# Cross-attention with residual, then a block-rounded gated feed-forward layer

A Trainium2 kernel in raw Bass, and a series of changes to it. Each change is traced through the code, then its result is given.

Each engine has its own instruction stream, and every hand-over between streams is a named semaphore. The printed slices fix B = LT = 4, so there are RT = 16 row tiles, with RING = FIRST = 4, TAIL = 12 and LAST = 15. The `turn` passes run attention, round the weights in blocks of 32 and split them into high and low parts; `run_slots` then walks row tiles 4 to 15, forming the hidden values of row r while hidden row j = r - 4 is split, transposed by DMA and multiplied by the down weights. Hidden rows 0 to 11 are scaled and rounded in `W[1]` and split into `hidden_parts`, which lies in `W[2]`; rows 12 to 15 use `W[0]`, `W[1]`, `W[2]`, `W[0]` and are transposed by the Tensor engine. `result_of` multiplies the down product by `odown_of(j)` and adds it to the residual row.

## The inputs

The reference program's inputs, by name, type and shape:

~~~text
x: float32 [4, 512, 512]
ctx_1024: float32 [4, 512, 256]
L0_xattn_Wq: float32 [128, 256]
L0_xattn_bq: float32 [128]
L0_xattn_Wk: float32 [128, 256]
L0_xattn_bk: float32 [128]
L0_ffn_gate_w: float32 [2048, 512]
L0_ffn_up_w: float32 [2048, 512]
L0_ffn_down_w: float32 [512, 2048]
~~~

## The kernel

This version passes the check below. Parts that the changes do not touch are left out, as marked.

~~~python
from contextlib import ExitStack, contextmanager
import concourse.bass as bass
from concourse import mybir
F32 = mybir.dt.float32
BF16 = mybir.dt.bfloat16
F16 = mybir.dt.float16
I32 = mybir.dt.int32
ALU = mybir.AluOpType
ACT = mybir.ActivationFunctionType
AX = mybir.AxisListType
P = 128
BLOCK = 32
FP8_MAX = 448.0
TINY = 1e-30
LN_EPS = 1e-5
MAGIC = float(2 ** 20)
MAGIC_FLOOR = 1.5 * 2 ** 14
EXPONENT_BITS = 0x7F800000
X_SCALE = float(2 ** 10)
ROOM = 64.0
TURN_STEPS = 20
SLOT_STEPS = 15
def xattn_ffn(nc, x, ctxT, wqT, bq, wkT, bk, gate_w, up_w, down_w, ident, out):
    B, L, H = x.shape
    C = ctxT.shape[1]
    I = gate_w.shape[0]
    LT = L // P
    HT = H // P
    CT = C // P
    IT = I // P
    CH = I // 512
    RT = B * LT
    UNIT = 2048
    GROUPS = UNIT // 512
    RING = LT
# ... lines 36 to 42 left out
    x1_dram = nc.dram_tensor("x1_dram", (RT, P, H), F32, kind="Internal").ap()
    with ExitStack() as stack:
        def sb(name, shape, dt):
            return stack.enter_context(nc.sbuf_tensor(name, shape, dt))
        def bank(name):
            return stack.enter_context(nc.psum_tensor(name, [P, 512], F32))
        def sem(name):
            return stack.enter_context(nc.semaphore(name))
# ... lines 51 to 54 left out
        X = sb("X", [P, LT, H], F32)
        h = sb("h", [P, RING, UNIT], F32)
        W = [sb(f"W{k}", [P, UNIT], F32) for k in range(3)]
        absW = sb("absW", [P, UNIT], BF16)
        AT = sb("AT", [P, HT, 512], F32)
# ... lines 60 to 70 left out
        NB = UNIT // BLOCK
# ... lines 72 to 95 left out
        XB = H // BLOCK
# ... lines 97 to 104 left out
        XT = R1
# ... lines 106 to 116 left out
        G = [bank(f"G{i}") for i in range(4)]
        TB = [bank(f"TB{i}") for i in range(2)]
        AB = [bank(f"AB{i}") for i in range(2)]
# ... lines 120 to 149 left out
        wabs_ready = sem("wabs_ready")
        wabs_used = sem("wabs_used")
        wd_ready = sem("wd_ready")
        turned = sem("turned")
        hi_ready = sem("hi_ready")
        rest_ready = sem("rest_ready")
        lo_ready = sem("lo_ready")
        xs_ready = sem("xs_ready")
        xr_ready = sem("xr_ready")
        xnorm_ready = sem("xnorm_ready")
        xv_ready = sem("xv_ready")
        xabs_ready = sem("xabs_ready")
        xd_ready = sem("xd_ready")
        xhi_ready = sem("xhi_ready")
        xlo_ready = sem("xlo_ready")
        gate_ready = sem("gate_ready")
        unscale_ready = sem("unscale_ready")
        up_ready = sem("up_ready")
        silu_ready = sem("silu_ready")
        h_ready = sem("h_ready")
        hv_ready = sem("hv_ready")
        habs_ready = sem("habs_ready")
        hd_ready = sem("hd_ready")
        hhi_ready = sem("hhi_ready")
        hlo_ready = sem("hlo_ready")
        down_ready = sem("down_ready")
        down_taken = sem("down_taken")
        class Steps:
            def __init__(self, s):
                self.s, self.base, self.n, self.turn, self.each = s, 0, 0, 0, 0
            def done(self, instruction):
                instruction.then_inc(self.s, 1)
                self.n += 1
            @property
            def value(self):
                return self.turn * self.each + (self.base + self.n)
            def enter(self, turn, each):
                self.base, self.n, self.turn, self.each = self.base + self.n, 0, turn, each
            def leave(self, turns):
                assert self.n == self.each, (self.n, self.each)
                self.base, self.n, self.turn, self.each = self.base + turns * self.each, 0, 0, 0
        ROWS0 = 2
        def unit(b, k):
            return (0, 1, 3)[k] if isinstance(b, int) and b == 0 else 3 * b + (k + 1)
        UNITS = 3 * B + 1
        def rows0_half(half):
            return (rows0[:, half * UNIT // 2:(half + 1) * UNIT // 2], slice(half * NB // 2, (half + 1) * NB // 2))
        def group(u, g):
            return g % 2, 4 * u + g
        TAIL = RT - RING
        def unit_part(gu, dn, k, g, b):
            if k < 2:
                return gu[:, g, k, b, :]
            return dn[:, 4 * g:4 * g + 4, bass.ds(b * P, P)]
        FIRST, LAST = RING, RT - 1
        def run_slots(slot, fori):
            slot(FIRST, result=False)
            with fori(FIRST + 1, LAST) as r:
                slot(r)
            slot(LAST, last=True)
        def hidden_rows(j):
            return W[(0, 1, 2, 0)[j - TAIL] if isinstance(j, int) and j >= TAIL else 1][:, :]
        hidden_parts = W[2][:, :].bitcast(F16).rearrange("p (a n) -> p a n", a=2)
        def tail_unit(j):
            return UNITS + j - TAIL
        def down_bank(j):
            return AB[(j - TAIL + 1) % 2 if isinstance(j, int) and j >= TAIL else 0]
        def odown_of(j):
            return odown[:, j - TAIL + 1 if isinstance(j, int) and j >= TAIL else 0, :]
        block = stack.enter_context(nc.Block())
        @block.sync
        def _(sp):
            def load_unit(b, k):
                rows = (gate_rows, up_rows, down_rows)[k]
                dst = W[k][:, :] if k == 2 else W[k][:, :].rearrange("p (t n) -> p t n", n=H)
                sp.dma_start(dst, rows[b]).then_inc(w_in[k], 16)
            def store_rows(b):
                sp.wait_ge(xm_taken, LT * b + LT)
                rows = x1_dram[bass.ds(b * LT, LT)].rearrange("t p h -> p t h")
                sp.dma_start(rows, X[:, :, :]).then_inc(x1_written, 16)
# ... lines 230 to 255 left out
            sp.wait_ge(turned, group(unit(B - 1, 0), 4)[1])
            sp.dma_start(row_in, x1_dram[FIRST]).then_inc(row_loaded, 16)
            store_rows(B - 1)
            sp.wait_ge(x1_written, 16 * B)
            def turn_row():
                sp.dma_start_transpose(xr[:, :, :].rearrange("p a (t n) -> p (a t) n", n=P),
                                       x_parts.rearrange("p a n -> p (a n)")).then_inc(xr_in, 16)
            def load_row(r):
                sp.dma_start(row_in, x1_dram[r]).then_inc(row_loaded, 16)
            def load_residual(j):
                sp.dma_start(row_out, x1_dram[j]).then_inc(residual_loaded, 16)
            def turn_hidden():
                for part in range(2):
                    sp.dma_start_transpose(hT[:, part, :, :], hidden_parts[:, part, :]).then_inc(hT_in, 16)
            def store_out(j):
                sp.wait_ge(down_taken, j + 1)
                sp.dma_start(out_rows[j], row_out).then_inc(out_written, 16)
            def slot(r):
                if not isinstance(r, int) or r > FIRST:
                    store_out(r - (RING + 1))
                sp.wait_ge(hlo_ready, r - (RING - 1))
                if not isinstance(r, int) or r > FIRST:
                    sp.wait_ge(out_written, 16 * r - 16 * RING)
                load_residual(r - RING)
                turn_hidden()
                if not isinstance(r, int) or r < LAST:
                    sp.wait_ge(xlo_ready, r - (FIRST - 2))
                    sp.wait_ge(up_ready, 4 * r + 4)
                    if not isinstance(r, int) or r < LAST - 1:
                        load_row(r + 2)
                    turn_row()
            sp.wait_ge(xlo_ready, 1)
            load_row(FIRST + 1)
            turn_row()
            slot(FIRST)
            with sp.Fori(FIRST + 1, LAST - 1) as r:
                slot(r)
            slot(LAST - 1)
            slot(LAST)
            for j in range(TAIL - 1, RT):
                store_out(j)
                sp.wait_ge(out_written, 16 * (j + 1))
                if j + 1 < RT:
                    load_residual(j + 1)
        @block.gpsimd
        def _(pool):
            own = Steps(pool_step)
            def carry_wait(n):
                nc.gpsimd.tensor_tensor(pool_idle[:, n:n + 1], mhalf[:, 0:1], mhalf[:, 0:1], ALU.mult)
            def inverse_std(m, n, ready):
                own.done(nc.gpsimd.tensor_scalar(veps[:, 0:n], m[:, :, 1], LN_EPS, 1.0, ALU.add, ALU.mult))
                own.done(nc.gpsimd.tensor_scalar(nmean[:, 0:n], m[:, :, 0], -1.0, 0.0, ALU.mult, ALU.add))
                pool.wait_ge(pool_step, own.value)
                own.done(nc.gpsimd.tensor_tensor(rstd[:, 0:n], veps[:, 0:n], mhalf[:, 0:n], ALU.pow))
                pool.wait_ge(pool_step, own.value)
                nc.gpsimd.tensor_tensor(nmr[:, 0:n], nmean[:, 0:n], rstd[:, 0:n], ALU.mult).then_inc(ready, 1)
            def unit_max(b, k):
                pool.wait_ge(smax_ready, 3 * b + (k + 1))
                carry_wait(1 + k)
                nc.gpsimd.partition_all_reduce(umax[:, k:k + 1], smax[:, k:k + 1], P,
                                               bass.bass_isa.ReduceOp.max).then_inc(umax_ready, 1)
            own.done(nc.gpsimd.memset(mhalf[:, :], -0.5))
            pool.wait_ge(pool_step, own.value)
            unit_max(0, 0)
            pool.wait_ge(stats_ready, 1)
            inverse_std(mv, LT, rstd_ready)
            unit_max(0, 1)
            pool.wait_ge(stats_ready, 2)
            inverse_std(mv, LT, rstd_ready)
            unit_max(0, 2)
            with pool.Fori(1, B) as b:
                own.enter(b - 1, 3)
                unit_max(b, 0)
                pool.wait_ge(stats_ready, b + 2)
                carry_wait(0)
                inverse_std(mv, LT, rstd_ready)
                unit_max(b, 1)
                unit_max(b, 2)
                own.leave(B - 1)
            with pool.Fori(0, RT - FIRST) as n:
                own.enter(n, 3)
                pool.wait_ge(xs_ready, n + 1)
                carry_wait(0)
                inverse_std(xmv[:, :].unsqueeze(1), 1, xr_ready)
                own.leave(RT - FIRST)
        @block.tensor
        def _(pe):
            def turn4(dst, tiles):
                for j, t in enumerate(tiles):
                    last = pe.matmul(dst[:, j * P:(j + 1) * P], t, idf[:, :], is_transpose=True,
                                     start=(j == 0), stop=(j == 3))
                return last
            def turn_group(u, g, tiles):
                which, n = group(u, g)
                if not isinstance(n, int) or n >= 2:
                    pe.wait_ge(lo_ready, n - 1)
                turn4(TB[which], tiles).then_inc(turned, 1)
            def subtract_hi(u, g, hi):
                which, n = group(u, g)
                pe.wait_ge(hi_ready, n + 1)
                pe.matmul(TB[which][:, :], neg_id[:, :], hi, start=False, stop=True,
                          skip_group_check=True).then_inc(rest_ready, 1)
            def half_products(pair, g, xhi, xlo, chunk):
                dst = G[2 * pair + g]
                m = 0
                for j in range(HT):
                    for a, w in ((xhi, gu_hi), (xhi, gu_lo), (xlo, gu_hi)):
                        last = pe.matmul(dst[:, :], a[:, j * P:(j + 1) * P], w[:, j, g, chunk, :],
                                         start=(m == 0), stop=(m == 3 * HT - 1))
                        m += 1
                last.then_inc((gate_ready, up_ready)[g], 1)
            def turn_unit(b, k):
                u = unit(b, k)
                pe.wait_ge(wd_ready, 3 * b + (k + 1))
                for pair in range(GROUPS // 2):
                    for g in (2 * pair, 2 * pair + 1):
                        if k < 2:
                            tiles = [W[k][:, t * H + g * P:t * H + (g + 1) * P] for t in range(4)]
                        else:
                            tiles = [W[k][:, (4 * g + t) * P:(4 * g + t + 1) * P] for t in range(4)]
                        turn_group(u, g, tiles)
# ... lines 377 to 380 left out
            def turn(b, attention=True, products=True):
                taken = 14 * b
                nothing = iter(())
                def half(r, g):
                    if products:
                        if r == 0 and g == 0:
                            pe.wait_ge(lo_ready, group(3 * b - 1, 4)[1])
                        if g == 0:
                            pe.wait_ge(h_ready, LT * b + (r - LT + 1))
                        half_products(r % 2, g, xT_hi[:, r, :], xT_lo[:, r, :], b - 1)
                def attend(step, *args):
                    if attention:
                        step(*args)
                def project(i):
                    w = (wq_sb, wk_sb)[i]
                    pe.wait_ge(ctx_in, 16 * b + 16)
                    if not isinstance(b, int):
                        pe.wait_ge(xm_taken, LT * b + (i - 1))
                    for t in range(CT):
                        last = pe.matmul(AB[i][:, :], w[:, t, :], ctx_sb[:, t, :], start=(t == 0), stop=(t == CT - 1))
                    last.then_inc(att_ready, 1)
                def energies(nt):
                    pe.wait_ge(att_taken, taken + max(nt + 1, 2))
                    pe.matmul(AB[nt % 2][:, :], qT[:, nt * P:(nt + 1) * P], kT,
                              start=True, stop=True).then_inc(energy_ready, 1)
                def turn_probs(nt):
                    pe.wait_ge(att_taken, taken + (nt + 7))
                    pe.wait_ge(probs_ready, LT * b + (nt + 1))
                    turn4(AB[nt % 2], [probs[:, nt, j * P:(j + 1) * P] for j in range(HT)]).then_inc(att_ready, 1)
                def turn_rows(lt):
                    if lt < 2:
                        pe.wait_ge(att_taken, taken + (lt + 5))
                    else:
                        pe.wait_ge(xm_taken, LT * b + (lt - 1))
                    pe.wait_ge(xn_ready, LT * b + (lt + 1))
                    turn4(AB[lt % 2], [xn[:, lt % 2, j * P:(j + 1) * P] for j in range(HT)]).then_inc(att_ready, 1)
                def attend_rows(lt, tiles=range(HT)):
                    if tiles[0] == 0:
                        pe.wait_ge(att_taken, taken + max(lt + 11, 12))
                    for j in tiles:
                        last = pe.matmul(AB[lt % 2][:, :], XT[:, lt % 2, j * P:(j + 1) * P], AT[:, j, :],
                                         start=(j == 0), stop=(j == HT - 1))
                    if tiles[-1] == HT - 1:
                        last.then_inc(xm_ready, 1)
                down = turn_unit(b - 1, 2) if products else nothing
                gate, up = (turn_unit(b, 0), turn_unit(b, 1)) if attention else (nothing, nothing)
# ... lines 427 to 488 left out
            def down_pass(j, g, passes):
                for k in range(4 * g, 4 * g + 4):
                    for a, w in passes:
                        last = pe.matmul(down_bank(j)[:, :], hT[:, a, k, :], (dn_hi, dn_lo)[w][:, k, :],
                                         start=(k == 0 and a == 0 and w == 0), stop=(k == IT - 1 and a == 1))
                if g == 3 and (1, 0) in passes:
                    last.then_inc(down_ready, 1)
            def slot(r, result=True, last=False):
                j = r - RING
                def products(c):
                    pe.wait_ge(h_ready, 4 * r + (c + 1))
                    half_products(c % 2, 0, xr[:, 0, :], xr[:, 1, :], c)
                    half_products(c % 2, 1, xr[:, 0, :], xr[:, 1, :], c)
                pe.wait_ge(xr_in, 16 * r - 16 * (FIRST - 1))
                for c in range(4):
                    products(c)
                pe.wait_ge(hT_in, 32 * j + 32)
                if result:
                    pe.wait_ge(down_taken, j)
                for g in range(GROUPS):
                    down_pass(j, g, ((0, 0), (0, 1), (1, 0)))
            run_slots(slot, pe.Fori)
            groups = [(j, g) for j in range(TAIL, RT) for g in range(GROUPS)]
            def hi_of(g):
                return hT[:, 0, 4 * g:4 * g + 4, :]
            def turn_next(j, g):
                if g == 0:
                    pe.wait_ge(hd_ready, j + 1)
                hw = hidden_rows(j)
                turn_group(tail_unit(j), g, [hw[:, (4 * g + t) * P:(4 * g + t + 1) * P] for t in range(4)])
# ... lines 519 to 533 left out
        def _(act):
            def take(dst, src, ready, count, signal, func=ACT.Copy, **kw):
                act.wait_ge(ready, count)
                nc.scalar.activation(dst, src, func, **kw).then_inc(signal, 1)
            def split_unit(u, dst, as_tiles=False, at_once=2):
                for first in range(0, GROUPS, at_once):
                    for part, ready, signal in ((0, turned, hi_ready), (1, rest_ready, lo_ready)):
                        for g in range(first, first + at_once):
                            which, n = group(u, g)
                            src = TB[which][:, :]
                            if as_tiles:
                                src = src.rearrange("p (j n) -> p j n", n=P)
                            take(dst(part, g), src, ready, n + 1, signal)
                        yield
            def split_weight(b, k):
                def dst(part, g):
                    return unit_part((gu_hi, gu_lo)[part], (dn_hi, dn_lo)[part], k, g, b)
                return split_unit(unit(b, k), dst, as_tiles=(k == 2))
            def unit_abs(b, k):
                if not isinstance(b, int) or b > 0 or k > 0:
                    act.wait_ge(wabs_used, 3 * b + k)
                act.wait_ge(wv_ready, 3 * b + (k + 1))
                nc.scalar.activation(absW[:, :], W[k][:, :], ACT.Abs, scale=MAGIC).then_inc(wabs_ready, 1)
            def silu_of(n, pair, factor):
                act.wait_ge(gate_ready, n + 1)
                nc.scalar.activation(silu[:, pair, :], G[2 * pair][:, :], ACT.Silu,
                                     scale=factor).then_inc(silu_ready, 1)
            def turn(b, attention=True, products=True):
                def silu_tile(r):
                    if products:
                        if r == 0:
                            act.wait_ge(unscale_ready, b)
                        silu_of(LT * b + (r - LT), r % 2, now_unscale[:, 0:1])
                def take_projection(i):
                    take((qT, kT)[i], AB[i][:, :], att_ready, 10 * b + (i + 1), att_taken,
                         func=ACT.Identity, bias=(bq_sb, bk_sb)[i][:, 0:1])
                def exponentials(nt):
                    act.wait_ge(nmax_ready, LT * b + (nt + 1))
                    nc.scalar.activation(probs[:, nt, :], AB[nt % 2][:, :], ACT.Exp, bias=nmax[:, nt:nt + 1],
                                         accum_out=esum[:, nt:nt + 1]).then_inc(att_taken, 1)
                def take_probs(nt):
                    take(AT[:, :, nt * P:(nt + 1) * P], AB[nt % 2][:, :].rearrange("p (j n) -> p j n", n=P),
                         att_ready, 10 * b + (nt + 5), att_taken)
                def normalize(lt):
                    if lt == 0:
                        act.wait_ge(rstd_ready, b + 1 if isinstance(b, int) and b == 0 else b + 2)
                    nc.scalar.activation(xn[:, lt % 2, :], X[:, lt, :], ACT.Identity,
                                         scale=rstd[:, lt:lt + 1], bias=nmr[:, lt:lt + 1]).then_inc(xn_ready, 1)
                def take_rows(lt):
                    take(XT[:, lt % 2, :], AB[lt % 2][:, :], att_ready, 10 * b + (lt + (3 if lt < 2 else 7)), att_taken)
# ... lines 584 to 652 left out
            def normalize_rows0():
                act.wait_ge(rstd_ready, 2)
                for lt in range(LT):
                    nc.scalar.activation(rows0[:, lt * H:(lt + 1) * H], X[:, lt, :], ACT.Identity,
                                         scale=rstd[:, lt:lt + 1], bias=nmr[:, lt:lt + 1]).then_inc(rows0_ready, 1)
            def rows0_absolutes(half):
                act.wait_ge(wabs_used, 2)
                act.wait_ge(rows0_v, half + 1)
                nc.scalar.activation(absW[:, half * UNIT // 2:(half + 1) * UNIT // 2], rows0_half(half)[0],
                                     ACT.Abs, scale=MAGIC).then_inc(rows0_abs, 1)
            act.wait_ge(consts_in, 80)
            act.wait_ge(x_in, 16)
            turn(0, products=False)
            rows0_absolutes(1)
            for _ in split_unit(ROWS0, lambda part, t: (xT_hi, xT_lo)[part][:, t, :]):
                pass
            act.wait_ge(rows0_d, 2)
            unit_abs(0, 2)
            with act.Fori(1, B) as b:
                turn(b)
            def normalize_row(r):
                act.wait_ge(xr_ready, r - (FIRST - 1))
                nc.scalar.activation(xw, row_in, ACT.Identity,
                                     scale=rstd[:, 0:1], bias=nmr[:, 0:1]).then_inc(xnorm_ready, 1)
            def row_abs(r):
                act.wait_ge(xv_ready, r - (FIRST - 1))
                nc.scalar.activation(absX, xw, ACT.Abs, scale=MAGIC).then_inc(xabs_ready, 1)
            def row_hi(r):
                act.wait_ge(xd_ready, r - (FIRST - 1))
                nc.scalar.activation(x_parts[:, 0, :], xw, ACT.Copy).then_inc(xhi_ready, 1)
            def hidden_abs(j):
                act.wait_ge(hv_ready, j + 1)
                nc.scalar.activation(absW[:, :], hidden_rows(j), ACT.Abs, scale=MAGIC).then_inc(habs_ready, 1)
            turn(B, attention=False)
            def hidden_hi(j):
                act.wait_ge(hd_ready, j + 1)
                if not isinstance(j, int) or j > 0:
                    act.wait_ge(hT_in, 32 * j)
                nc.scalar.activation(hidden_parts[:, 0, :], hidden_rows(j), ACT.Copy).then_inc(hhi_ready, 1)
            def slot(r, result=True, last=False):
                j = r - RING
                if result:
                    hidden_abs(j)
                silu_of(4 * r, 0, unscale[:, 0, 0:1])
                hidden_hi(j)
                silu_of(4 * r + 1, 1, unscale[:, 0, 1:2])
                if last:
                    hidden_abs(TAIL)
                else:
                    normalize_row(r + 1)
                silu_of(4 * r + 2, 0, unscale[:, 0, 2:3])
                if not last:
                    row_abs(r + 1)
                    row_hi(r + 1)
                silu_of(4 * r + 3, 1, unscale[:, 0, 3:4])
            run_slots(slot, act.Fori)
            for j in range(TAIL, RT):
                def dst(part, g):
                    return hT[:, part, 4 * g:4 * g + 4, :]
                split = split_unit(tail_unit(j), dst, as_tiles=True, at_once=1)
                for step, _ in enumerate(split):
                    if step == (0, 0, 1, -1)[j - TAIL]:
                        hidden_abs(j + 1)
        @block.vector
        def _(dve):
            own = Steps(dve_step)
            def carry_wait():
                dve.tensor_copy(dve_idle[:, :], bq_sb[:, :])
            def then(instruction):
                own.done(instruction)
                dve.wait_ge(dve_step, own.value)
            def blocks(t):
                return t.rearrange("p (b k) -> p b k", k=BLOCK)
            def each_block(s):
                return s.unsqueeze(2).broadcast_to([P, s.shape[1], BLOCK])
            def block_scales(src, am, sc):
                then(dve.tensor_reduce(am, blocks(src), AX.X, ALU.max, apply_absolute_value=True))
                then(dve.tensor_scalar(sc, am, 1.0 / FP8_MAX, TINY, ALU.mult, ALU.max))
            def power_of_two(p2, rp2, largest):
                then(dve.tensor_scalar(p2.bitcast(I32), largest.bitcast(I32), EXPONENT_BITS, None, ALU.bitwise_and))
                then(dve.reciprocal(rp2, p2))
            def round_e4m3(v, av, read=None):
                then(dve.scalar_tensor_tensor(v, av, MAGIC_FLOOR, v, ALU.max, ALU.add))
                last = dve.scalar_tensor_tensor(v, av, MAGIC_FLOOR, v, ALU.max, ALU.subtract)
                if read is None:
                    then(last)
                else:
                    last.then_inc(read[0], 1)
                    dve.wait_ge(*read)
            def row_stats(n):
                for lt in range(LT):
                    last = dve.bn_stats(stats[:, lt, :], X[:, lt, :])
                then(last)
                if not isinstance(n, int):
                    carry_wait()
                for lt in range(LT):
                    last = dve.bn_aggr(mv[:, lt, :], stats[:, lt, :])
                last.then_inc(stats_ready, 1)
            def unit_scale(b, k):
                dve.wait_ge(w_in[k], 16 * b + 16)
                then(dve.tensor_reduce(amax[:, :], blocks(W[k][:, :]), AX.X, ALU.max, apply_absolute_value=True))
                yield
                then(dve.tensor_scalar(scale[:, k, :], amax[:, :], 1.0 / FP8_MAX, TINY, ALU.mult, ALU.max))
                dve.tensor_reduce(smax[:, k:k + 1], scale[:, k, :], AX.X, ALU.max).then_inc(smax_ready, 1)
                then(dve.reciprocal(rscale[:, :], scale[:, k, :]))
                dve.tensor_tensor(blocks(W[k][:, :]), blocks(W[k][:, :]), each_block(rscale[:, :]),
                                  ALU.mult).then_inc(wv_ready, 1)
                yield
            def unit_round(b, k):
# ... lines 762 to 771 left out
                dve.tensor_tensor(blocks(W[k][:, :]), blocks(W[k][:, :]), each_block(dscale[:, :]),
                                  ALU.mult).then_inc(wd_ready, 1)
                yield
            def all_of(steps):
                for _ in steps:
                    pass
            def hidden_of(n, pair, dst, factor):
                dve.wait_ge(silu_ready, n + 1)
                dve.wait_ge(up_ready, n + 1)
                dve.scalar_tensor_tensor(dst, G[2 * pair + 1][:, :], factor, silu[:, pair, :],
                                         ALU.mult, ALU.mult).then_inc(h_ready, 1)
            def keep_unscale(b):
                dve.wait_ge(h_ready, LT * b + 2)
                if not isinstance(b, int):
                    carry_wait()
                dve.tensor_copy(now_unscale[:, :], unscale[:, 0:2, bass.ds(b, 1)]).then_inc(unscale_ready, 1)
                dve.wait_ge(unscale_ready, b + 1)
            def turn(b, attention=True, products=True):
                def hidden_tile(r):
                    if products:
                        hidden_of(LT * b + (r - LT), r % 2, h[:, r, bass.ds((b - 1) * 512, 512)], now_unscale[:, 1:2])
                def add_attention(lt):
                    dve.wait_ge(xm_ready, LT * b + (lt + 1))
                    dve.tensor_tensor(X[:, lt, :], X[:, lt, :], AB[lt % 2][:, :], ALU.add).then_inc(xm_taken, 1)
                def row_max(nt):
                    dve.wait_ge(energy_ready, LT * b + (nt + 1))
                    dve.tensor_reduce(nmax[:, nt:nt + 1], AB[nt % 2][:, :], AX.X, ALU.max,
                                      negate=True).then_inc(nmax_ready, 1)
                def divide_rows():
                    dve.wait_ge(att_taken, 14 * b + 6)
                    then(dve.reciprocal(rsum[:, :], esum[:, :]))
                    for nt in range(LT):
                        dve.tensor_scalar(probs[:, nt, :], probs[:, nt, :], rsum[:, nt:nt + 1], None,
                                          ALU.mult).then_inc(probs_ready, 1)
                if not attention:
                    stats_of_row(FIRST)
# ... lines 808 to 874 left out
            dve.wait_ge(consts_in, 80)
            dve.tensor_scalar(neg_id[:, :], idf[:, :], -1.0, None, ALU.mult).then_inc(const_ready, 1)
            dve.sem_inc(h_ready, 2)
            down = turn(0, products=False)
            for half in range(2):
                dve.wait_ge(rows0_ready, 2 * half + 2)
                rows, cols = rows0_half(half)
                block_scales(rows, xamax[:, cols], xscale[:, cols])
                dve.tensor_scalar(dscale[:, cols], xscale[:, cols], -X_SCALE, None, ALU.mult)
                then(dve.reciprocal(rscale[:, cols], xscale[:, cols]))
                dve.tensor_tensor(blocks(rows), blocks(rows), each_block(rscale[:, cols]),
                                  ALU.mult).then_inc(rows0_v, 1)
            for half in range(2):
                rows, cols = rows0_half(half)
                dve.wait_ge(rows0_abs, half + 1)
                round_e4m3(rows, absW[:, half * UNIT // 2:(half + 1) * UNIT // 2])
                dve.tensor_tensor(blocks(rows), blocks(rows), each_block(dscale[:, cols]),
                                  ALU.mult).then_inc(rows0_d, 1)
            dve.wait_ge(rows0_d, 2)
            keep_unscale(0)
            next(down)
            all_of(unit_round(0, 2))
            turn(1)
            with dve.Fori(2, B) as b:
                own.enter(b - 2, TURN_STEPS)
                turn(b)
                own.leave(B - 2)
            def stats_of_row(r):
                dve.wait_ge(row_loaded, 16 * (r - (FIRST - 1)))
                then(dve.bn_stats(xstats[:, :], row_in))
                if not isinstance(r, int):
                    carry_wait()
                dve.bn_aggr(xmv[:, :], xstats[:, :]).then_inc(xs_ready, 1)
            def scale_row(r):
                dve.wait_ge(xnorm_ready, r - (FIRST - 1))
                block_scales(xw, xamax[:, 0:XB], xscale[:, 0:XB])
                dve.tensor_scalar(xdscale[:, :], xscale[:, 0:XB], -X_SCALE, None, ALU.mult)
                then(dve.reciprocal(xrscale[:, :], xscale[:, 0:XB]))
                dve.tensor_tensor(blocks(xw), blocks(xw), each_block(xrscale[:, :]), ALU.mult).then_inc(xv_ready, 1)
            def round_row(r):
                dve.wait_ge(xabs_ready, r - (FIRST - 1))
                round_e4m3(xw, absX)
                dve.tensor_tensor(blocks(xw), blocks(xw), each_block(xdscale[:, :]), ALU.mult).then_inc(xd_ready, 1)
            def row_lo(r):
                dve.wait_ge(xhi_ready, r - (FIRST - 1))
                dve.tensor_tensor(x_parts[:, 1, :], xw, x_parts[:, 0, :], ALU.subtract).then_inc(xlo_ready, 1)
            def hidden_lo(j):
                dve.wait_ge(hhi_ready, j + 1)
                dve.tensor_tensor(hidden_parts[:, 1, :], hidden_rows(j), hidden_parts[:, 0, :],
                                  ALU.subtract).then_inc(hlo_ready, 1)
            def scale_hidden(j):
                rows = h[:, j % RING, :]
                hw = hidden_rows(j)
                then(dve.tensor_reduce(amax[:, :], blocks(rows), AX.X, ALU.max, apply_absolute_value=True))
                yield
                then(dve.tensor_scalar(scale[:, 0, :], amax[:, :], 1.0 / FP8_MAX, TINY, ALU.mult, ALU.max))
                then(dve.tensor_reduce(smax[:, 0:1], scale[:, 0, :], AX.X, ALU.max))
                power_of_two(hpow2[:, :], hrpow2[:, :], smax[:, 0:1])
                dve.tensor_scalar(dscale[:, :], scale[:, 0, :], hrpow2[:, 0:1], -ROOM, ALU.mult, ALU.mult)
                then(dve.reciprocal(rscale[:, :], scale[:, 0, :]))
                if isinstance(j, int) and j == TAIL + 2:
                    dve.wait_ge(hT_in, 32 * TAIL)
                elif isinstance(j, int) and j == TAIL + 3:
                    dve.wait_ge(turned, group(tail_unit(TAIL), 4)[1])
                elif not isinstance(j, int):
                    dve.wait_ge(hlo_ready, j)
                dve.tensor_tensor(blocks(hw), blocks(rows), each_block(rscale[:, :]), ALU.mult).then_inc(hv_ready, 1)
                yield
            def round_hidden(j):
                hw = hidden_rows(j)
                dve.wait_ge(habs_ready, j + 1)
                round_e4m3(hw, absW[:, :])
                then(dve.tensor_scalar(odown_of(j), unscale[:, 2, :], hpow2[:, 0:1], 1.0 / ROOM, ALU.mult, ALU.mult))
                dve.tensor_tensor(blocks(hw), blocks(hw), each_block(dscale[:, :]), ALU.mult).then_inc(hd_ready, 1)
            def result_of(j):
                dve.wait_ge(residual_loaded, 16 * j + 16)
                dve.wait_ge(down_ready, j + 1)
                for n in range(HT):
                    cols = slice(n * P, (n + 1) * P)
                    last = dve.scalar_tensor_tensor(row_out[:, cols], down_bank(j)[:, cols], odown_of(j)[:, n:n + 1],
                                                    row_out[:, cols], ALU.mult, ALU.add)
                last.then_inc(down_taken, 1)
            turn(B, attention=False)
            def slot(r, result=True, last=False):
                def chunk(c):
                    hidden_of(4 * r + c, c % 2, h[:, r % RING, c * 512:(c + 1) * 512], unscale[:, 1, c:c + 1])
                if result:
                    result_of(r - (RING + 1))
                    dve.wait_ge(down_taken, r - RING)
                    round_hidden(r - RING)
                if not last:
                    stats_of_row(r + 1)
                chunk(0)
                hidden_lo(r - RING)
                chunk(1)
                if last:
                    all_of(scale_hidden(TAIL))
                    round_hidden(TAIL)
                    chunk(2)
                    all_of(scale_hidden(TAIL + 1))
                    chunk(3)
                else:
                    scale_row(r + 1)
                    chunk(2)
                    round_row(r + 1)
                    row_lo(r + 1)
                    chunk(3)
                    all_of(scale_hidden(r - (RING - 1)))
            @contextmanager
            def fori(first, end):
                with dve.Fori(first, end) as r:
                    own.enter(r - first, SLOT_STEPS)
                    yield r
                    own.leave(end - first)
            run_slots(slot, fori)
            third = scale_hidden(TAIL + 2)
            next(third)
            round_hidden(TAIL + 1)
            result_of(TAIL - 1)
            next(third)
            fourth = scale_hidden(TAIL + 3)
            next(fourth)
            result_of(TAIL)
            round_hidden(TAIL + 2)
            next(fourth)
            result_of(TAIL + 1)
            round_hidden(TAIL + 3)
            result_of(TAIL + 2)
            result_of(TAIL + 3)
def kernel(x, ctx_1024, L0_xattn_Wq, L0_xattn_bq, L0_xattn_Wk, L0_xattn_bk, L0_ffn_gate_w, L0_ffn_up_w, L0_ffn_down_w):
    import numpy as np
    import concourse.bacc as bacc
    from concourse.bass_utils import run_bass_kernel_spmd
    arrays = {
# ... lines 1009 to 1020 left out
    args = [nc.dram_tensor(f"in_{n}", a.shape, mybir.dt.from_np(a.dtype), kind="ExternalInput").ap()
            for n, a in arrays.items()]
    out = nc.dram_tensor("out_y", arrays["x"].shape, F32, kind="ExternalOutput").ap()
# ... lines 1024 to 1027 left out
~~~

## The check

Each version is built for the chip and then run in the instruction-level simulator with its race detector on. The run must end, and the outputs must be finite and agree with the reference within bounds. A version can fail by a data race (a PSUM bank conflict among them), a semaphore race, a deadlock, NaN or inf, wrong values, a read of memory that it has not written, or a refusal by the build. The simulator fills memory that was never written with NaN and refuses most reads of bytes that still belong to an earlier tile.

## Change 1, to the kernel above

~~~diff
--- before.py
+++ after.py
@@ -171,6 +171,7 @@
         habs_ready = sem("habs_ready")
         hd_ready = sem("hd_ready")
         hhi_ready = sem("hhi_ready")
+        hrest_in = sem("hrest_in")
         hlo_ready = sem("hlo_ready")
         down_ready = sem("down_ready")
         down_taken = sem("down_taken")
@@ -332,12 +333,23 @@
                 unit_max(b, 1)
                 unit_max(b, 2)
                 own.leave(B - 1)
-            with pool.Fori(0, RT - FIRST) as n:
-                own.enter(n, 3)
+            def row_std(n):
                 pool.wait_ge(xs_ready, n + 1)
                 carry_wait(0)
                 inverse_std(xmv[:, :].unsqueeze(1), 1, xr_ready)
-                own.leave(RT - FIRST)
+            def hidden_rest(j):
+                pool.wait_ge(hhi_ready, j + 1)
+                if not isinstance(j, int):
+                    carry_wait(1)
+                nc.gpsimd.dma_start(hidden_rows(j), hidden_parts[:, 0, :],
+                                    accum_op=ALU.add).then_inc(hrest_in, 16)
+            row_std(0)
+            with pool.Fori(1, RT - FIRST) as n:
+                own.enter(n - 1, 3)
+                hidden_rest(n - 1)
+                row_std(n)
+                own.leave(RT - FIRST - 1)
+            hidden_rest(TAIL - 1)
         @block.tensor
         def _(pe):
             def turn4(dst, tiles):
@@ -688,7 +700,10 @@
                 act.wait_ge(hd_ready, j + 1)
                 if not isinstance(j, int) or j > 0:
                     act.wait_ge(hT_in, 32 * j)
-                nc.scalar.activation(hidden_parts[:, 0, :], hidden_rows(j), ACT.Copy).then_inc(hhi_ready, 1)
+                nc.scalar.activation(hidden_parts[:, 0, :], hidden_rows(j), ACT.Copy, scale=-1.0).then_inc(hhi_ready, 1)
+            def hidden_lo(j):
+                act.wait_ge(hrest_in, 16 * j + 16)
+                nc.scalar.activation(hidden_parts[:, 1, :], hidden_rows(j), ACT.Copy, scale=-1.0).then_inc(hlo_ready, 1)
             def slot(r, result=True, last=False):
                 j = r - RING
                 if result:
@@ -703,6 +718,8 @@
                 silu_of(4 * r + 2, 0, unscale[:, 0, 2:3])
                 if not last:
                     row_abs(r + 1)
+                hidden_lo(j)
+                if not last:
                     row_hi(r + 1)
                 silu_of(4 * r + 3, 1, unscale[:, 0, 3:4])
             run_slots(slot, act.Fori)
@@ -918,10 +935,6 @@
             def row_lo(r):
                 dve.wait_ge(xhi_ready, r - (FIRST - 1))
                 dve.tensor_tensor(x_parts[:, 1, :], xw, x_parts[:, 0, :], ALU.subtract).then_inc(xlo_ready, 1)
-            def hidden_lo(j):
-                dve.wait_ge(hhi_ready, j + 1)
-                dve.tensor_tensor(hidden_parts[:, 1, :], hidden_rows(j), hidden_parts[:, 0, :],
-                                  ALU.subtract).then_inc(hlo_ready, 1)
             def scale_hidden(j):
                 rows = h[:, j % RING, :]
                 hw = hidden_rows(j)
@@ -930,14 +943,17 @@
                 then(dve.tensor_scalar(scale[:, 0, :], amax[:, :], 1.0 / FP8_MAX, TINY, ALU.mult, ALU.max))
                 then(dve.tensor_reduce(smax[:, 0:1], scale[:, 0, :], AX.X, ALU.max))
                 power_of_two(hpow2[:, :], hrpow2[:, :], smax[:, 0:1])
-                dve.tensor_scalar(dscale[:, :], scale[:, 0, :], hrpow2[:, 0:1], -ROOM, ALU.mult, ALU.mult)
+                dve.tensor_scalar(dscale[:, :], scale[:, 0, :], hrpow2[:, 0:1],
+                                  -ROOM if isinstance(j, int) and j >= TAIL else ROOM, ALU.mult, ALU.mult)
                 then(dve.reciprocal(rscale[:, :], scale[:, 0, :]))
                 if isinstance(j, int) and j == TAIL + 2:
                     dve.wait_ge(hT_in, 32 * TAIL)
                 elif isinstance(j, int) and j == TAIL + 3:
                     dve.wait_ge(turned, group(tail_unit(TAIL), 4)[1])
-                elif not isinstance(j, int):
+                elif not isinstance(j, int) or j == 1:
                     dve.wait_ge(hlo_ready, j)
+                elif j == TAIL + 1:
+                    dve.wait_ge(hlo_ready, TAIL)
                 dve.tensor_tensor(blocks(hw), blocks(rows), each_block(rscale[:, :]), ALU.mult).then_inc(hv_ready, 1)
                 yield
             def round_hidden(j):
@@ -965,7 +981,6 @@
                 if not last:
                     stats_of_row(r + 1)
                 chunk(0)
-                hidden_lo(r - RING)
                 chunk(1)
                 if last:
                     all_of(scale_hidden(TAIL))
~~~

The change moves the subtraction that forms `hidden_parts[:, 1, :]` from the Vector engine to an accumulating DMA issued by GpSimd plus an ACT copy, and flips signs to suit. Two things are to be checked: whether `hhi_ready`, `hrest_in` and `hlo_ready` order every access to `hidden_rows(j)` without a wait cycle, and whether both halves of `hidden_parts` reach `turn_hidden` with the original sign.

`round_hidden(j)` raises `hd_ready`; ACT's `hidden_hi` waits for it, reads `hidden_rows(j)` and raises `hhi_ready` to j + 1. Pool waits for that count ahead of `dma_start`, and the Trainium skill's DMA page places such waits on the issuing sequencer. `hidden_lo` waits for the full `16 * j + 16`, then raises `hlo_ready`. `W[1]` is next overwritten behind `hlo_ready`: rows 2 to 11 by the loop branch, rows 1 and 13 by the new cases; row 12 uses `W[0]`. `hidden_hi(j + 1)` rewrites the DMA's source only after `hT_in` counts row j's transposes, which SP issues behind `hlo_ready`.

ACT issues `hidden_hi(j)` before the `normalize_row` that needs Pool's following `row_std`. In the last slot Vector runs `all_of(scale_hidden(TAIL))` and `chunk(2)` before its wait for 12, so ACT reaches `hidden_lo(11)`. In the other slots Vector's wait on `hlo_ready` comes last, after the `scale_row` that `row_abs`, ahead of `hidden_lo`, needs. Accesses are ordered and no circle forms.

`round_e4m3` leaves minus the rounded value. With `ROOM` the row is -v. `scale=-1.0` makes part 0 the fp16 hi of v; the DMA leaves -v + hi; the second `scale=-1.0` stores v - hi. Both halves carry the original sign.

Verdict: it passes the check.

Result: the version passed the check.

## Change 2, on top of change 1

~~~diff
--- before.py
+++ after.py
@@ -346,8 +346,8 @@
             row_std(0)
             with pool.Fori(1, RT - FIRST) as n:
                 own.enter(n - 1, 3)
+                row_std(n)
                 hidden_rest(n - 1)
-                row_std(n)
                 own.leave(RT - FIRST - 1)
             hidden_rest(TAIL - 1)
         @block.tensor
@@ -935,6 +935,10 @@
             def row_lo(r):
                 dve.wait_ge(xhi_ready, r - (FIRST - 1))
                 dve.tensor_tensor(x_parts[:, 1, :], xw, x_parts[:, 0, :], ALU.subtract).then_inc(xlo_ready, 1)
+            def hidden_lo(j):
+                dve.wait_ge(hhi_ready, j + 1)
+                dve.tensor_tensor(hidden_parts[:, 1, :], hidden_rows(j), hidden_parts[:, 0, :],
+                                  ALU.subtract).then_inc(hlo_ready, 1)
             def scale_hidden(j):
                 rows = h[:, j % RING, :]
                 hw = hidden_rows(j)
~~~

The change puts `row_std(n)` before `hidden_rest(n - 1)` in the GpSimd loop and adds a `hidden_lo` definition to the Vector block. Two things are to be checked: whether each `hidden_rest` DMA, that for `TAIL - 1` included, starts after its `hhi_ready` count with no wait cycle through `xs_ready` and `hrest_in`, and whether `hlo_ready` rises exactly once per row.

In `hidden_rest(j)`, `pool.wait_ge(hhi_ready, j + 1)` stands ahead of `dma_start`, and the Trainium skill's DMA page has semaphore waits made on the issuing sequencer before dispatch. Trips n = 1 to 11 cover rows 0 to 10; the call after the loop waits for 12, which `hidden_hi(11)` supplies.

`row_std(n)` needs `xs_ready` n + 1, from `stats_of_row(n + 4)` in Vector slot n + 3. Ahead of it Vector waits for `hlo_ready` up to n - 1, hence for `hrest_in` of rows up to n - 2, whose DMA Pool issued one trip earlier. `hidden_hi(n - 1)` precedes ACT's `normalize_row(n + 4)`, which waits for `row_std(n)`, and that no longer stands behind the wait for `hidden_hi(n - 1)`. No cycle exists. The loop's `carry_wait(1)` writes have `row_std`'s `pool_step` waits between them, and the integer call makes none.

The diff adds a Vector definition of `hidden_lo` and no call to it. ACT's slot calls ACT's own `hidden_lo(j)` once for each r from 4 to 15, so `hlo_ready` rises twelve times, once per row, matching SP's `r - (RING - 1)`.

Verdict: it passes the check.

Result: the version passed the check.

## Change 3, on top of change 1

~~~diff
--- before.py
+++ after.py
@@ -339,15 +339,14 @@
                 inverse_std(xmv[:, :].unsqueeze(1), 1, xr_ready)
             def hidden_rest(j):
                 pool.wait_ge(hhi_ready, j + 1)
-                if not isinstance(j, int):
-                    carry_wait(1)
+                carry_wait(1)
                 nc.gpsimd.dma_start(hidden_rows(j), hidden_parts[:, 0, :],
                                     accum_op=ALU.add).then_inc(hrest_in, 16)
             row_std(0)
             with pool.Fori(1, RT - FIRST) as n:
                 own.enter(n - 1, 3)
+                row_std(n)
                 hidden_rest(n - 1)
-                row_std(n)
                 own.leave(RT - FIRST - 1)
             hidden_rest(TAIL - 1)
         @block.tensor
~~~

The change puts `row_std(n)` before `hidden_rest(n - 1)` in the GpSimd loop and makes `carry_wait(1)` unconditional in `hidden_rest`. Two things are to be checked: whether the waits on `xs_ready`, `hhi_ready` and `hrest_in` form no cycle in the new order, and whether every accumulating DMA, that for `TAIL - 1` included, starts only after `hhi_ready` covers its row.

`row_std(n)` waits for `stats_of_row(n + 4)`; the Vector work ahead of that needs `hrest_in` only for rows up to n - 2, whose DMA went out one trip earlier, so no cycle forms. `pool.wait_ge(hhi_ready, j + 1)` precedes every `dma_start`, with count 12 for row 11. Both places hold.

`carry_wait(1)` writes `pool_idle[:, 1:2]` and signals no semaphore. Between trips `row_std` puts `pool_step` waits between two such writes. Trip 11 now ends with `hidden_rest(n - 1)`, and `hidden_rest(TAIL - 1)` follows at once, its own `carry_wait(1)` writing the same column. Its one wait, `hhi_ready` 12, comes from `hidden_hi(11)`, which ACT issues behind `normalize_row(15)`. That covers Pool through the `nmr` product raising `xr_ready` to 12, just before the first write; `hrest_in` counts the DMA, not that write.

The Trainium skill's GPSIMD page says that an instruction's completion gates what waits on its semaphore and does not hold back the next Pool instruction, so the detector meets two unordered writes. On a chip both store the same 0.25, so the bytes would not suffer.

Verdict: it fails with a data race.

Result: the version failed with a data race.

~~~text
RaceCondition: Single-core race (core 0)
WRITE(pool_idle) without proper synchronization with prior op WRITE(pool_idle) which is Pool instruction #158, but this WRITE is only synchronized with Pool instructions through #157.
Prior Instruction I-337 :  PL TensorTensor wait:S[hhi_ready]>=R[Pool_Pool___fori_313_i_snap_316] out=[dt.float32@pool_idle_set+1:[[4, 128], [1, 1]]] in=[dt.float32@mhalf_set:[[4, 128], [1, 1]], dt.float32@mhalf_set:[[4, 128], [1, 1]]] op=AluOpType.mult 
Current Instruction I-342 :  PL TensorTensor wait:S[hhi_ready]>=12 out=[dt.float32@pool_idle_set+1:[[4, 128], [1, 1]]] in=[dt.float32@mhalf_set:[[4, 128], [1, 1]], dt.float32@mhalf_set:[[4, 128], [1, 1]]] op=AluOpType.mult 
~~~

## Change 4, to the kernel above

~~~diff
--- before.py
+++ after.py
@@ -936,8 +936,10 @@
                     dve.wait_ge(hT_in, 32 * TAIL)
                 elif isinstance(j, int) and j == TAIL + 3:
                     dve.wait_ge(turned, group(tail_unit(TAIL), 4)[1])
-                elif not isinstance(j, int):
+                elif not isinstance(j, int) or j == 1:
                     dve.wait_ge(hlo_ready, j)
+                elif j == TAIL + 1:
+                    dve.wait_ge(hlo_ready, TAIL)
                 dve.tensor_tensor(blocks(hw), blocks(rows), each_block(rscale[:, :]), ALU.mult).then_inc(hv_ready, 1)
                 yield
             def round_hidden(j):
~~~

The change makes `scale_hidden` wait on `hlo_ready` for `j == 1` and `j == TAIL + 1` before it writes `hidden_rows(j)`. Two things are to be checked: whether `hidden_lo` has already been issued for the awaited row when the Vector engine reaches each new wait, and whether the branches, read in order, give every integer and loop value of `j` the wait it needs.

`slot(FIRST, result=False)` has r = 4: Vector issues `hidden_lo(r - RING)`, row 0, after `chunk(0)`, and reaches `scale_hidden(1)` only at the slot's end. `hidden_lo(0)` waits for `hhi_ready` 1 from ACT's `hidden_hi(0)`, which needs nothing from row 1, and raises `hlo_ready` to 1. In the last slot, r = 15, `hidden_lo(11)` again follows `chunk(0)`, while `scale_hidden(TAIL + 1)` follows `chunk(2)`. Rows 0 to 11 each raise `hlo_ready` once, making 12, which equals TAIL. Each awaited increment is therefore issued ahead of its wait.

Integers 14 and 15 leave by the first two branches. For loop values 2 to 11 `not isinstance(j, int)` is true, so `or` stops there and the wait is for `j`, meaning row j - 1 is split. Integer 1 takes that branch with count 1. Integer 13 reaches `j == TAIL + 1` and waits for 12, since `W[1]` held row 11. Integers 0 and 12 wait for nothing: no hidden row precedes row 0, and row 12 goes to `W[0]`. Each value gets the wait it needs.

Verdict: it passes the check.

Result: the version passed the check.
